# A change to a kernel

A Trainium2 kernel in raw Bass. Each change is traced through the code before it is run; then its result is given, and at the end why.

## The inputs

From the reference program:

~~~python
kernel_name = 'mk_perceiver_d2_seqx_r4_4034c3'
~~~

The reference program's inputs, by name, type and shape:

~~~text
x: float32 [2, 64, 1024]
ctx_4096: float32 [2, 1024, 1024]
L0_xattn_W_lin1: float32 [128, 512]
L0_xattn_b_lin1: float32 [128]
L0_xattn_W_lin2: float32 [128, 512]
L0_xattn_b_lin2: float32 [128]
L0_xattn_W_conv1: float32 [64, 128]
L0_xattn_W_conv2: float32 [128, 128]
L0_xattn_W_conv3: float32 [64, 256]
L0_attn_wq: float32 [1024, 1024]
L0_attn_wk: float32 [1024, 1024]
L0_attn_wv: float32 [1024, 1024]
L0_attn_wo: float32 [1024, 1024]
L0_ffn_W_base: float32 [1024, 1024]
L0_ffn_b_base: float32 [1024]
L0_ffn_W_gate: float32 [8, 1024]
L0_ffn_W_thr: float32 [1024]
L0_ffn_b_thr: float32 [1]
L0_ffn_A_w: float32 [8, 16, 1024]
L0_ffn_B_w: float32 [8, 1024, 16]
L1_xattn_Wq: float32 [1024, 4096]
L1_xattn_Wk: float32 [1024, 512]
L1_xattn_Wv: float32 [1024, 512]
L1_xattn_Wo: float32 [4096, 1024]
L1_attn_wq: float32 [4096, 1024]
L1_attn_wk: float32 [1024, 1024]
L1_attn_wv: float32 [1024, 1024]
L1_attn_wo: float32 [1024, 4096]
L1_ffn_router_weight: float32 [64, 1024]
L1_ffn_router_bias: float32 [64]
L1_ffn_expert_bias: float32 [64, 1024]
~~~

## The kernel

This version passes the check below. Parts that the changes do not touch are left out, as marked.

~~~python
from contextlib import ExitStack
import concourse.bass as bass
from concourse import mybir
F32 = mybir.dt.float32
F16 = mybir.dt.float16
I32 = mybir.dt.int32
U32 = mybir.dt.uint32
ALU = mybir.AluOpType
ACT = mybir.ActivationFunctionType
AX = mybir.AxisListType
P = 128
B, C, N = 2, 64, 1024
NBLK = N // P
METHODS = 4
KW = 10
# ... lines 16 to 20 left out
HALF = BP // 2
# ... lines 22 to 28 left out
KT = N // P
KV = N + C
CHUNK = 4096
SLOTS = 3
CTX_OPEN = 28
ARENA = 19616
H0 = 2
WEIGHTS = (["aq0", "aq1", "ak0", "ak1", "av0", "av1", "ao0", "ao1", "base0", "base1"]
           + [f"xq{i}" for i in range(8)] + ["xk", "xv"] + [f"xo{i}" for i in range(8)]
           + [f"sq{i}" for i in range(8)] + ["sk0", "sk1", "sv0", "sv1"] + [f"so{i}" for i in range(8)])
# ... lines 39 to 45 stand in the diff
KVT = 9
SPLIT_FROM = WEIGHTS.index("base0")
SPLIT = WEIGHTS[SPLIT_FROM:]
PARTS = 4
PART = CHUNK // PARTS
WSCALE = 256.0
def build(nc, a, out):
    ctx = ExitStack()
    with ctx:
        def sb(name, shape, dt):
            return ctx.enter_context(nc.sbuf_tensor(name, shape, dt))
        def sem(name):
            return ctx.enter_context(nc.semaphore(name))
        def dram(name, shape, dt=F32):
            return nc.dram_tensor(name, shape, dt, kind="Internal").ap()
        x = sb("x", [P, N], F32)
        ident = sb("ident", [P, P], F32)
# ... lines 63 to 113 left out
        def place(n, *dims):
            lo = spot[0]
            spot[0] += n
            assert spot[0] <= ARENA, spot[0]
            return arena[:, lo:lo + n]
        def heads(ap, n):
            return ap.rearrange("p (h n) -> p h n", n=n)
# ... lines 121 to 123 left out
        aq, ak, av, rot = place(N), place(N), place(N), place(N)
# ... lines 125 to 128 left out
        wgate = place(KT * GATES).rearrange("p (k n) -> p k n", k=KT)
        lora_b, bbase = place(N), place(N)
        gates, lora, loraT, bthr = place(GATES + 1), place(P), place(P), place(1)
        spot[0] = common
        sq = place(4 * N)
        soT = heads(sq, P)
        xqT = place(4 * N).rearrange("p (b h n) -> p b h n", b=B, h=32)
        sqT = heads(arena[:, common + 4 * N:common + 8 * N], P)
        shared = spot[0]
        vlat = place(512)
        xp = place(2 * KV).rearrange("p (k n) -> p k n", k=2)
# ... lines 140 to 147 stand in the diff
        wroute = place(KT * 64).rearrange("p (k n) -> p k n", k=KT)
        ebias, rbias = place(N), place(64)
        route = place(5 * 64).rearrange("p (k n) -> p k n", k=5)
        rT = place(P)
        xqTs = xqT.rearrange("p b h n -> p (b h n)").bitcast(F16).rearrange("p (z b h n) -> p z b h n", z=2, b=B, h=32)
        vlats = vlat.bitcast(F16).rearrange("p (z n) -> p z n", z=2)
        xpTs = xpT.rearrange("p k t n -> p k (t n)").bitcast(F16).rearrange("p k (z t n) -> p k z t n", z=2, t=KVT)
        soTs = sq.bitcast(F16).rearrange("p (z h n) -> p z h n", z=2, h=32)
        gsum = sb("gsum", [P, 2, 4, 4], F32)
        xsum = sb("xsum", [P, 2, 8], F32)
# ... lines 158 to 183 left out
        hTs = wlin[:].rearrange("p w l n -> p (w l n)").bitcast(F16).rearrange("p (z k n) -> p z k n", z=2, k=KT)
# ... lines 185 to 194 left out
        ps_s = ctx.enter_context(nc.psum_tensor("ps_s", [P, 2, 2, 512], F32))
        ps_pt = ctx.enter_context(nc.psum_tensor("ps_pt", [P, 2, 512], F32))
        ps_o = ctx.enter_context(nc.psum_tensor("ps_o", [P, 512], F32))
        ps_vh = ctx.enter_context(nc.psum_tensor("ps_vh", [P, 512], F32))
# ... lines 199 to 204 left out
        y_ps = (ps_vh[:], ps_f)
        x_bank = (ps_o, ps_vh)
        proj_bank = (ps_o[:], ps_h)
        keys_d = dram("keys_d", (64, P))
        feat_d = [dram(f"feat_d{l}", (P, N)) for l in range(2)]
        sorted_d = [dram(f"sorted_d{r}", (METHODS * N, C)) for r in range(RUNS)]
        names = ("xk_lo xk_hi ctx0_lo ctx0_hi xv_in ctx1_in ctx2_in ctx3_in x_in ident_in coord_in const_in vchain minmax_ready minmax_all pow_ready pow_done ln_ready feat_out0 "
                 "keyT_ps keycol_ready keys_out keyrow_in keyrow_free rank_ready fnT_ps fnT_ev "
                 "fsr_in fsT_ps fsT_ev fc_in fh_ready wp_ps wp_ev c16_ready c32_ready hc_ps hc_ready "
                 "counted key_ready fsp_ready stats_ready ctx_ps ctx_ev "
                 "wp_low xt_ready s_done y_done t_done att_done hrow_ev o_done row_max sub_done exp_done row_sum recip_ready norm_done "
# ... lines 216 to 224 stand in the diff
        slot_in = [sem(f"slot_in{i}") for i in range(SLOTS)]
        ctx_place = {"xk": ring[:, 0, :], "ctx0": ring[:, 2, :], "xv": ring[:, 1, :],
                     "ctx1": vals[:, NBLK:2 * NBLK, :].rearrange("p k n -> p (k n)"),
                     "ctx2": arena[:, fs_off:fs_off + CHUNK], "ctx3": ring[:, 2, :]}
        SPLITS = ["xk", "ctx1", "xv", "ctx2", "ctx3"]
        spare_at = {"xk": hc_off, "xv": mx_off, "ctx1": fsr_off, "ctx2": fsr_off + N, "ctx3": o_off}
# ... lines 231 to 252 left out
        def split_parts(nm):
            c = SPLIT.index(nm)
            if c < SPLIT.index("xo0"):
                lo = high_spot + CHUNK // 2 * (c % 2)
                high = arena[:, lo:lo + CHUNK // 2]
            elif nm == "xo0":
                high = arena[:, 0:CHUNK // 2]
            else:
                high = keysT[:].rearrange("p h n -> p (h n)")[:, CHUNK // 2 * (c % 4):CHUNK // 2 * (c % 4 + 1)]
            slot = ring[:, loads[nm][0], :]
            low = slot.bitcast(F16).rearrange("p (q z n) -> p q z n", q=PARTS, z=2)[:, :, 0, :]
            return high.bitcast(F16).rearrange("p (q n) -> p q n", q=PARTS), low, slot.rearrange("p (q n) -> p q n", q=PARTS)
# ... lines 265 to 292 left out
        def _(sp):
            def first_parts(part):
                for nm in FIRST[0:2]:
                    c = slice(CHUNK // 2 * part, CHUNK // 2 * (part + 1))
                    sp.dma_start(ctx_place[nm][:, c], a["wstream"][stream_row[nm]][:, c]).then_inc(S[f"{nm}_{('lo', 'hi')[part]}"], 16)
            sp.dma_start(coord, a["coords"]).then_inc(S["coord_in"], 16)
            sp.dma_start(x[:], a["x"]).then_inc(S["x_in"], 16)
            sp.dma_start(ident[:], a["ident"]).then_inc(S["ident_in"], 16)
            first_parts(0)
            for dst, src in ((lower[:], "lower"),
# ... lines 303 to 305 left out
                sp.dma_start(dst, a[src]).then_inc(S["const_in"], 16)
# ... lines 307 to 318 left out
            def centres_in(r):
# ... lines 320 to 329 left out
                for t in range(2):
                    for h in range(2):
                        src = feat_d[layer]
# ... lines 333 to 401 left out
        def xt_body(pool, u):
# ... lines 403 to 410 left out
            for f in range(2):
# ... lines 412 to 415 left out
                dst = xt[:, u % 2, :, KW * HALF * f:KW * HALF * (f + 1)].rearrange("p t (n k) -> p t n k", k=KW)
# ... lines 417 to 422 left out
        def _(pool):
# ... lines 424 to 475 left out
            def split_kv(lo, hi):
                for i in range(lo, hi):
                    raw, low, high = kv_tile(i)
                    if i:
                        pool.wait_ge(S["kv_split"], i)
                    nc.gpsimd.tensor_copy(kv_tmp, raw).then_inc(S["kv_hi"], 1)
                    pool.wait_ge(S["kv_hi"], i + 1)
                    nc.gpsimd.tensor_tensor(low, raw, kv_tmp, ALU.subtract).then_inc(S["kv_lo"], 1)
                    pool.wait_ge(S["kv_lo"], i + 1)
                    nc.gpsimd.tensor_copy(high, kv_tmp).then_inc(S["kv_split"], 1)
# ... lines 486 to 532 left out
        def sorted_transposes(pe, r, q):
# ... lines 534 to 542 left out
            for k in range(4):
                src = fsp[r][:, 4 * h + k, 128 * t:128 * t + 128]
# ... lines 545 to 547 left out
        def _(pe):
# ... lines 549 to 593 left out
            def scores(u, par, layer):
# ... lines 595 to 605 left out
                for half in range(2):
# ... lines 607 to 609 left out
                    for g in range(4):
                        for k in range(2):
                            for j in range(4):
# ... lines 613 to 615 left out
                                for hb in range(2):
                                    xs = xt[64 * hb:64 * hb + 64, par, k, TROWS * a:TROWS * (a + 1)]
                                    c0 = 32 * (2 * g + k)
# ... lines 619 to 621 left out
            def values(u, par, layer, i):
# ... lines 623 to 629 left out
                bank = y_bank[i % 2]
                for jj in range(per):
                    a = per * i + jj
                    for hl in range(2):
                        for qd in (0, 2, 1, 3):
                            hb, k = divmod(qd, 2)
# ... lines 636 to 647 left out
            def attend(u, par, layer):
# ... lines 649 to 653 left out
                for g in range(4):
                    for j in range(4):
                        a, c0 = tile_at(layer, g, j), P * g + 32 * j
# ... lines 657 to 734 left out
            norms = [0]
            def transpose_tokens(n):
                for h in range(2):
                    pe.wait_ge(S["hn_ready"], 2 * n + h + 1)
                    for k in range(4):
                        mm = nc.tensor.transpose(ps_pt[:, h, k * P:(k + 1) * P], hn[:, (4 * h + k) * P:(4 * h + k + 1) * P], ident[:])
                    mm.then_inc(S["hT_ps"], 1)
                norms[0] = n
            def token_tiles():
                for k in range(KT):
                    if k % 4 == 0:
                        pe.wait_ge(S["hT_ev"], 2 * min(norms[0], 2) + k // 4 + 1)
# ... lines 747 to 753 stand in the diff
                w = chunk(pe, nm)
                bank = bank_for(nm)
                for k in token_tiles():
                    mm = nc.tensor.matmul(bank, hT[:, k, :], w[:, k, :], start=k == 0, stop=k == KT - 1)
                mm.then_inc(S["proj_ps"], 1)
            def split_terms(nm, stationary, emit):
                c = SPLIT.index(nm)
                high, low, _ = split_parts(nm)
                for part in range(PARTS):
                    pe.wait_ge(S["wide_lo"], PARTS * c + part + 1)
                    emit(part, stationary[0], high[:, part], True)
                    emit(part, stationary[0], low[:, part], True)
                pe.wait_ge(S["hT_lo"], 2 * norms[0])
                for part in range(PARTS):
                    emit(part, stationary[1], high[:, part], False)
            def project_split(nm):
                bank = bank_for(nm)
                pe.wait_ge(S["hT_hi"], 2 * norms[0])
                count = [0]
                def emit(part, l, w, first):
                    for k in range(2 * part, 2 * part + 2):
                        count[0] += 1
                        mm = nc.tensor.matmul(bank, l[:, k, :], w[:, 512 * (k % 2):512 * (k % 2) + 512],
                                              start=count[0] == 1, stop=count[0] == 3 * KT)
# ... lines 778 to 783 stand in the diff
                    mm = nc.tensor.matmul(bank[:, 0:cols], hT[:, k, :], w[:, k, :], start=k == 0, stop=k == KT - 1)
# ... lines 785 to 795 stand in the diff
                mm.then_inc(S["turn_ps"], 1)
            def group_scores(n):
                if n >= 2:
                    pe.wait_ge(S["g_masked"], n - 1)
                bank = ps_s[:, 0, n % 2]
# ... lines 801 to 816 left out
            def group_outputs(n):
                pe.wait_ge(S["g_tev"], n + 1)
                if n >= AGROUPS + 2:
                    pe.wait_ge(S["g_olo"], n - 1 - AGROUPS)
                elif n >= 2:
                    pe.wait_ge(S["g_oev"], n - 1)
                bank = proj_bank[n % 2]
# ... lines 824 to 833 left out
            def output_split(names, j):
                c = SPLIT.index(names[j])
                high, low, _ = split_parts(names[j])
                last = j == len(names) - 1
                for h, k in [(h, k) for h in range(2) for k in range(4)] if last else [(h, k) for k in range(4) for h in range(2)]:
                    pe.wait_ge(S["wide_lo"], PARTS * c + k + 1)
# ... lines 840 to 844 left out
                    if last and (h, k) == (0, 3):
                        mm.then_inc(S["y0_ps"], 1)
                mm.then_inc(S["y_ps"] if last else S["w_used"], 1)
            def output_chunk(names, j, oT):
# ... lines 849 to 853 left out
                for h, k in [(h, k) for h in range(2) for k in range(4)] if last else [(h, k) for k in range(4) for h in range(2)]:
# ... lines 855 to 857 left out
                    if last and (h, k) == (0, 3):
                        mm.then_inc(S["y0_ps"], 1)
                mm.then_inc(S["y_ps"] if last else S["w_used"], 1)
            def groups(lo, hi, names, oT, values):
                per = (hi - lo) // len(names)
                def map_chunk(n):
                    if n >= lo and (n - lo) % per == per - 1:
                        pe.wait_ge(*((S["g_olo"], n + 1 - AGROUPS) if n >= AGROUPS else (S["g_oev"], n + 1)))
# ... lines 866 to 869 left out
                pe.wait_ge(S["proj_ev"], PROJ.index(values) + 1)
# ... lines 871 to 885 left out
            pe.wait_ge(S["turn_ev"], 4)
# ... lines 887 to 890 left out
            for h in range(2):
                pe.wait_ge(S["hT_hi"], 2 * norms[0])
                count = [0]
                def emit(part, l, w, first):
                    for k in range(2 * part, 2 * part + 2):
                        count[0] += 1
                        mm = nc.tensor.matmul(y_ps[h], l[:, k, :], w[:, 512 * (k % 2):512 * (k % 2) + 512],
                                              start=count[0] == 1, stop=False, skip_group_check=True)
                        if count[0] == 3 * KT:
                            mm.then_inc(S["w_used"], 1)
                split_terms(f"base{h}", (hTs[:, 0], hTs[:, 1]), emit)
            pe.wait_ge(S["gate_ready"], 1)
            nc.tensor.transpose(ps_pt[:, 0, 0:P], lora, ident[:]).then_inc(S["gateT_ps"], 1)
            pe.wait_ge(S["gateT_ev"], 1)
            for h in range(2):
                nc.tensor.matmul(y_ps[h], loraT, lora_b[:, 512 * h:512 * h + 512], start=False, stop=True, skip_group_check=True)\
# ... lines 907 to 931 stand in the diff
                if n >= 2:
                    pe.wait_ge(S["t_exp"], n - 1)
                else:
                    pe.wait_ge(S["x_ready"], 2)
                qh, ql = (xqTs[:, z, b, 8 * h + 2 * g:8 * h + 2 * g + 2, :].rearrange("p h n -> p (h n)") for z in range(2))
                for i, (l, part) in enumerate(((qh, 1), (qh, 0), (ql, 1))):
# ... lines 938 to 941 left out
                mm.then_inc(S["t_s"], 1)
            def tail_scores(c):
                if c >= 2:
                    pe.wait_ge(S["tail_ev"], c - 1)
                for n in range(8 * c, 8 * c + 8):
                    b, h, g = n // 16, n // 4 % 4, n % 4
                    qh, ql = (xqTs[:, z, b, 8 * h + 2 * g:8 * h + 2 * g + 2, :].rearrange("p h n -> p (h n)") for z in range(2))
                    for i, (l, part) in enumerate(((qh, 1), (qh, 0), (ql, 1))):
                        lo = 2 * N + 64 * part
                        mm = nc.tensor.matmul(x_bank[c % 2][:, 64 * (n % 8):64 * (n % 8) + 64], l, keys16[:, h, b, lo:lo + 64],
# ... lines 952 to 958 stand in the diff
                    if j == 2 and n >= 2:
                        pe.wait_ge(S["t_olo"], n - 1)
                    for k in range(4 * j, min(4 * j + 4, KVT)):
                        lo, hi = k * P, min(k * P + P, KV)
                        if k == KVT - 1 and n >= XTILES // 2:
                            lo = hi - P
                        dst = ps_pt[:, j, (k % 4) * P:(k % 4 + 1) * P] if j < 2 else x_bank[n % 2][0:hi - lo, P:2 * P]
                        mm = nc.tensor.transpose(dst, xp[:, n % 2, lo:hi], ident[:])
                    mm.then_inc(S["t_t"], 1)
            def x_outputs(n):
                b, h, g = n // 16, n // 4 % 4, n % 4
                hb = slice(h * P, (h + 1) * P)
                pe.wait_ge(S["t_plo"], 3 * n + 3)
                for k in range(KVT):
                    if k < KVT - 1:
                        (vl, vh), (ph, pl) = (vals16[:, NBLK * b + k, 512 * z:512 * z + 512] for z in range(2)), (xpTs[:, n % 2, z, k, :] for z in range(2))
# ... lines 975 to 1007 stand in the diff
            small_product("route", wroute, 64)
            pe.wait_ge(S["route_ready"], 1)
            nc.tensor.transpose(ps_pt[0:64, 0, 0:P], route[:, 4, :], ident[:]).then_inc(S["routeT_ps"], 1)
            pe.wait_ge(S["routeT_ev"], 1)
            for h in range(2):
                mm = nc.tensor.matmul(y_ps[h], rT[0:64, :], ebias[0:64, 512 * h:512 * h + 512], start=True, stop=True)
            mm.then_inc(S["y_ps"], 1)
        @block.scalar
        def _(act):
            for h in range(2):
                act.wait_ge(S["fnT_ps"], h + 1)
                nc.scalar.copy(fn[:, 4 * h:4 * h + 4, :], ps_f.rearrange("p (k c) -> p k c", k=4)).then_inc(S["fnT_ev"], 1)
            def ctx_out(lo, hi):
                for g in range(lo, hi):
                    c, j = divmod(g, 8)
                    act.wait_ge(S["ctx_ps"], g + 1)
                    if j < 4:
                        lo_ = (c // 2) * KV + (c % 2) * 512
                        dst = keysT[:, j, lo_:lo_ + 512]
                    else:
                        dst = vals[:, 4 * c + j - 4, :]
                    if c == 0:
                        nc.scalar.copy(dst, ctx_bank(g)).then_inc(S["ctx_ev"], 1)
                    else:
                        nc.scalar.activation(dst, ctx_bank(g), ACT.Copy, scale=1.0 / WSCALE).then_inc(S["ctx_ev"], 1)
# ... lines 1033 to 1040 left out
            def sorted_out(r, q):
# ... lines 1042 to 1045 left out
                nc.scalar.copy(fs[r % 2][:, t, 5 + 512 * h:5 + 512 * h + 512], sorted_bank(r, q)).then_inc(S["fsT_ev"], 1)
            def high_parts(lo, hi):
                for n in range(lo, hi):
                    nm, k = SPLITS[n // KT], n % KT
                    if k == 0:
                        if nm[0] == "c":
                            act.wait_ge(S[nm + "_in"], 16)
                        act.wait_ge(S["ctx_ps"], 4 if nm == "xk" else 8 if nm == "xv" else 1)
                        if nm == "ctx3":
                            act.wait_ge(S["keyT_ps"], 1)
                        if nm[0] == "x":
                            w = ctx_place[nm]
                            nc.scalar.activation(w, w, ACT.Copy, scale=WSCALE).then_inc(S["scaled"], 1)
                            act.wait_ge(S["scaled"], 1 + (nm == "xv"))
                    if k >= 2:
                        act.wait_ge(S["lo_done"], n - 1)
                    nc.scalar.copy(pair(nm, k)[0], raw_tile(nm, k)).then_inc(S["hi_done"], 1)
            done = 0
            for g in range(CTX_OPEN - 1):
                ctx_out(g, g + 1)
                if g == 4:
                    act.wait_ge(S["keyT_ps"], 1)
                    nc.scalar.copy(keycol, ps_f[0:64, 0:P]).then_inc(S["keycol_ready"], 1)
# ... lines 1069 to 1102 left out
            def exponentials(u):
                act.wait_ge(S["sub_done"], u + 1)
                pr = p_sb[:, u % 2, :, 0:TROWS]
                nc.scalar.activation(pr, pr, ACT.Exp, scale=0.125).then_inc(S["exp_done"], 1)
            def probs_out(u):
# ... lines 1108 to 1110 left out
                nc.scalar.copy(pt_sb, pt_bank).then_inc(S["pt_ev"], 1)
            def rows_out(u):
# ... lines 1113 to 1116 left out
                nc.scalar.copy(h_sb[:, 0:w], h_bank[:, 0:w]).then_inc(S["hrow_ev"], 1)
# ... lines 1118 to 1142 left out
            def tokens_out(n):
                if n < 2 or n == 4:
                    for h in range(2):
                        act.wait_ge(S["hT_ps"], 2 * n + h + 1)
                        nc.scalar.copy(hT[:, 4 * h:4 * h + 4, :], heads(ps_pt[:, h], P)).then_inc(S["hT_ev"], 1)
                if n in (1, 2, 3):
                    for h in range(2):
                        act.wait_ge(S["hT_ps"], 2 * n + h + 1)
                        nc.scalar.copy(hTs[:, 0, 4 * h:4 * h + 4, :], heads(ps_pt[:, h], P)).then_inc(S["hT_hi"], 1)
            def split_high(nm, lo=0, hi=PARTS):
                s, v = loads[nm]
                high, _, raw = split_parts(nm)
# ... lines 1155 to 1158 left out
                for q in range(lo, hi):
                    nc.scalar.activation(high[:, q], raw[:, q], ACT.Copy, scale=WSCALE).then_inc(S["wide_hi"], 1)
            def proj_out(nm, dst, rows=P):
                g = PROJ.index(nm)
                act.wait_ge(S["proj_ps"], g + 1)
                w = dst.shape[-1] if len(dst.shape) == 2 else 512
# ... lines 1165 to 1170 stand in the diff
                    nc.scalar.copy(dst, src).then_inc(S["proj_ev"], 1)
            def turn_out(nm, dst):
                n = TURNS.index(nm)
                act.wait_ge(S["turn_ps"], n + 1)
                src = ps_pt[:, n % 2]
                src = src.rearrange("p (h b n) -> p h b n", h=4, b=B) if len(dst.shape) == 4 else heads(src, P)
                nc.scalar.copy(dst, src).then_inc(S["turn_ev"], 1)
            def group_exp(n, scale):
# ... lines 1179 to 1184 left out
            def group_turn_out(n):
# ... lines 1186 to 1188 left out
                nc.scalar.copy((gpT if n < AGROUPS else spT)[:, n % 2], heads(ps_pt[:, n % 2], P)).then_inc(S["g_tev"], 1)
            def group_out(n):
                act.wait_ge(S["g_pv"], n + 1)
                if n < AGROUPS:
                    q = slice(64 * (n % 2), 64 * (n % 2) + 64)
                    dst = aoT[q, 4 * (n // 2):4 * (n // 2) + 4, :]
                    src = heads(proj_bank[n % 2][q, :], P)
                else:
                    dst = soTs[:, 0, 4 * (n - AGROUPS):4 * (n - AGROUPS) + 4, :]
                    src = heads(proj_bank[n % 2], P)
                nc.scalar.copy(dst, src).then_inc(S["g_oev"], 1)
# ... lines 1200 to 1225 left out
            proj_out("gates", gates[:, 0:GATES])
            act.wait_ge(S["gate_max"], 1)
            nc.scalar.activation(tiny[:, 8:16], gates[:, 128:136], ACT.Exp, bias=tiny[:, 1:2], accum_out=tiny[:, 2:3])
            nc.scalar.activation(tiny[:, 4:5], tiny[:, 3:4], ACT.Exp, scale=-1.0).then_inc(S["gate_exp"], 1)
            split_high("xq0")
            act.wait_ge(S["gateT_ps"], 1)
            nc.scalar.copy(loraT, ps_pt[:, 0, 0:P]).then_inc(S["gateT_ev"], 1)
# ... lines 1233 to 1243 stand in the diff
            def x_exp(n):
# ... lines 1245 to 1250 stand in the diff
                nc.scalar.activation(xp[:, k, N:KV], xtail[:, n, :], ACT.Exp, bias=xsum[:, k, 3:4],
                                     scale=root, accum_out=xsum[:, k, 5:6]).then_inc(S["t_exp"], 1)
            def x_turn_out(n):
                for j in range(3):
                    m = 3 * n + j
                    if j == 0 and n >= 2:
                        act.wait_ge(S["t_pv"], n - 1)
                    act.wait_ge(S["t_t"], m + 1)
                    if j < 2:
                        nc.scalar.copy(xpTs[:, n % 2, 0, 4 * j:4 * j + 4, :], heads(ps_pt[:, j], P)).then_inc(S["t_tev"], 1)
# ... lines 1261 to 1271 stand in the diff
            tail_out(0)
            x_exp(0)
# ... lines 1274 to 1284 stand in the diff
                split_high(f"xo{i}")
            split_high("sq0")
# ... lines 1287 to 1304 stand in the diff
            act.wait_ge(S["route_max"], 1)
            nc.scalar.activation(route[:, 1, :], route[:, 1, :], ACT.Exp, bias=tiny[:, 1:2], accum_out=tiny[:, 2:3])\
                .then_inc(S["route_exp"], 1)
            act.wait_ge(S["routeT_ps"], 1)
            nc.scalar.copy(rT[0:64, :], ps_pt[0:64, 0, 0:P]).then_inc(S["routeT_ev"], 1)
        @block.vector
        def _(dve):
            chain = [0]
            def link(ins):
                chain[0] += 1
                ins.then_inc(S["vchain"], 1)
                dve.wait_ge(S["vchain"], chain[0])
# ... lines 1317 to 1340 left out
            V.tensor_scalar(f0, x[:], small[:, 0:1], small[:, 2:3], ALU.subtract, ALU.mult).then_inc(S["ln_ready"], 1)
# ... lines 1342 to 1362 left out
            for bit in range(9, 0, -1):
                low = (1 << bit) - 1
# ... lines 1365 to 1386 left out
            sv = spread.rearrange("p i m n -> p (i m n)")
# ... lines 1388 to 1480 left out
            def run_output(r):
                layer, b = divmod(r, B)
                O = OUTC[layer]
                if layer:
                    dve.wait_ge(S["fsp_ready"], RUNS if b else 1)
                    raw, dst = arena[:, mxw[r]:mxw[r] + N], f2[b]
# ... lines 1487 to 1573 left out
            def split_low(nm, lo=0, hi=PARTS):
                c = SPLIT.index(nm)
                high, low, raw = split_parts(nm)
# ... lines 1577 to 1585 left out
            def layer_norm(n):
                for h in range(2):
                    c = slice(512 * h, 512 * h + 512)
                    if n:
                        dve.wait_ge(S["y_ps"] if h else S["y0_ps"], n)
                        if n == 1:
                            V.tensor_tensor(x[:, c], x[:, c], y_ps[h], ALU.add).then_inc(S["x_ready"] if h else S["x_half"], 1)
                        else:
                            V.scalar_tensor_tensor(x[:, c], y_ps[h], 1.0 / WSCALE, x[:, c], ALU.mult, ALU.add)\
                                .then_inc(S["x_ready"] if h else S["x_half"], 1)
                        dve.wait_ge(S["x_ready"] if h else S["x_half"], n)
# ... lines 1597 to 1606 left out
            def group_max(n, mask, scale):
# ... lines 1608 to 1617 left out
                V.tensor_scalar(gsum[:, k, 1, :], gsum[:, k, 0, :], -scale, None, ALU.mult).then_inc(S["g_negmax"], 1)
            def group_recip(n):
                dve.wait_ge(S["g_exp"], n + 1)
                V.reciprocal(gsum[:, n % 2, 3, :], gsum[:, n % 2, 2, :]).then_inc(S["g_recip"], 1)
            def group_low(n):
                dve.wait_ge(S["g_oev"], n + 1)
                z = [soTs[:, i, 4 * (n - AGROUPS):4 * (n - AGROUPS) + 4, :] for i in range(2)]
                V.tensor_tensor(z[1], heads(proj_bank[n % 2], P), z[0], ALU.subtract).then_inc(S["g_olo"], 1)
# ... lines 1626 to 1643 left out
            for i, v in enumerate((aq, ak)):
                dve.wait_ge(S["proj_ev"], 2 * i + 2)
# ... lines 1646 to 1653 left out
                V.tensor_tensor(v3, v3, r3, ALU.add).then_inc(S["rope_ready"], 1)
                dve.wait_ge(S["rope_ready"], i + 1)
# ... lines 1656 to 1662 left out
            dve.wait_ge(S["proj_ev"], PROJ.index("gates") + 1)
            link(V.tensor_reduce(tiny[:, 0:1], gates[:, 128:136], AX.X, ALU.max))
            link(V.tensor_scalar(tiny[:, 1:2], tiny[:, 0:1], -1.0, None, ALU.mult))
            V.tensor_tensor(tiny[:, 3:4], gates[:, 136:137], bthr, ALU.add).then_inc(S["gate_max"], 1)
            dve.wait_ge(S["gate_exp"], 1)
# ... lines 1668 to 1670 left out
            link(V.tensor_scalar(tiny[:, 7:8], tiny[:, 7:8], 0.125, None, ALU.mult))
            link(V.tensor_scalar(tiny[:, 8:16], tiny[:, 8:16], tiny[:, 5:6], tiny[:, 7:8], ALU.mult, ALU.subtract))
            link(V.tensor_scalar(tiny[:, 8:16], tiny[:, 8:16], 0.0, None, ALU.max))
            link(V.tensor_reduce(tiny[:, 16:17], tiny[:, 8:16], AX.X, ALU.add))
            link(V.tensor_scalar(tiny[:, 17:18], tiny[:, 16:17], 0.0, None, ALU.is_equal))
            link(V.tensor_tensor(tiny[:, 18:19], tiny[:, 16:17], tiny[:, 17:18], ALU.add))
            link(V.reciprocal(tiny[:, 19:20], tiny[:, 18:19]))
            link(V.tensor_scalar(tiny[:, 24:32], tiny[:, 8:16], tiny[:, 19:20], 2.0 * WSCALE, ALU.mult, ALU.mult))
            V.tensor_tensor(heads(lora, 16), heads(gates[:, 0:128], 16), tiny[:, 24:32].unsqueeze(2).broadcast_to([P, 8, 16]),
                            ALU.mult).then_inc(S["gate_ready"], 1)
# ... lines 1681 to 1707 stand in the diff
                dve.wait_ge(S["t_s"], n + 1)
                link(V.tensor_reduce(xsum[:, k, 0:1], ps_s[:, k].rearrange("p g n -> p (g n)"), AX.X, ALU.max))
                V.tensor_scalar(xsum[:, k, 3:4], xsum[:, k, 0:1], tailmax[:, n:n + 1], -root, ALU.max, ALU.mult)\
                    .then_inc(S["t_max"], 1)
            def tail_max(c):
# ... lines 1713 to 1724 stand in the diff
            for c in range(1, 4):
# ... lines 1726 to 1732 stand in the diff
                    if j < 2:
                        z = [xpTs[:, n % 2, i, 4 * j:4 * j + 4, :] for i in range(2)]
                        src = heads(ps_pt[:, j], P)
                    else:
                        q = slice(64 * (n // 16), 64 * (n // 16) + 64)
                        z = [xpTs[q, n % 2, i, 8, :] for i in range(2)]
                        src = x_bank[n % 2][q, P:2 * P]
                    V.tensor_tensor(z[1], src, z[0], ALU.subtract).then_inc(S["t_plo"], 1)
            def x_low(n):
                b, h, g = n // 16, n // 4 % 4, n % 4
# ... lines 1743 to 1759 stand in the diff
            layer_norm(3)
            tokens_low(3)
            for c in range(SPLIT.index("sq1"), SPLIT.index("so0")):
                split_low(SPLIT[c])
            dve.wait_ge(S["late2_in"], LATE2)
            groups(AGROUPS, AGROUPS + SGROUPS, samebatch, root, [f"so{i}" for i in range(8)])
            layer_norm(4)
            dve.wait_ge(S["proj_ev"], PROJ.index("route") + 1)
            link(V.tensor_tensor(route[:, 1, :], route[:, 0, :], rbias, ALU.add))
            link(V.tensor_reduce(tiny[:, 0:1], route[:, 1, :], AX.X, ALU.max))
            V.tensor_scalar(tiny[:, 1:2], tiny[:, 0:1], -1.0, None, ALU.mult).then_inc(S["route_max"], 1)
# ... lines 1771 to 1778 left out
            dve.wait_ge(S["y_ps"], 5)
# ... lines 1780 to 1856 left out
~~~

## The check

Each version is built for the chip and then run in the instruction-level simulator with its race detector on. The run must end, and the outputs must be finite and agree with the reference within bounds. A version can fail by a data race, a semaphore race, a deadlock, NaN or inf, wrong values, a read of memory that it has not written, or a refusal by the build. The simulator fills memory that was never written with NaN and refuses most reads of bytes that still belong to an earlier tile.

## Change 1, to the kernel above

~~~diff
--- before.py
+++ after.py
@@ -39,7 +39,8 @@
 PROJ = (["aq0", "aq1", "ak0", "ak1", "av0", "av1", "gates"] + [f"xq{i}" for i in range(8)] + ["xk", "xv"]
         + [f"sq{i}" for i in range(8)] + ["sk0", "sk1", "sv0", "sv1", "route"])
 GATES = 128 + 8 + 1
-TURNS = (["aq0", "aq1", "ak0", "ak1"] + [f"xq{i}" for i in range(8)] + [f"sq{i}" for i in range(8)] + ["sk0", "sk1"])
+TURNS = ["aq0", "aq1", "ak0", "ak1"]
+LOWED = [f"xq{i}" for i in range(8)] + ["xk", "xv"]
 AGROUPS = 4
 SGROUPS = 8
 XTILES = 32
@@ -140,8 +141,9 @@
         xpT = place(2 * KVT * P).rearrange("p (k t n) -> p k t n", k=2, t=KVT)
         xtail = heads(place(XTILES * 64), 64)
         tailmax = place(XTILES)
+        xrow = place(2 * P).rearrange("p (k n) -> p k n", k=2)
         spot[0] = shared
-        sk, sv, skT = place(N), place(N), heads(place(N), P)
+        sv, skT = place(N), heads(place(N), P)
         sp_ = place(2 * 512).rearrange("p (k h n) -> p k h n", k=2, h=4)
         spT = place(2 * 512).rearrange("p (k h n) -> p k h n", k=2, h=4)
         samebatch = place(P)
@@ -216,9 +218,9 @@
                  "y_ev pt_ev h_read feat_ready feat_out h3_ps x1_ready x_ready out_done "
                  "late_in late2_in hn_ready hT_ps hT_ev scaled hi_done lo_done w_used proj_ps proj_ev rope_ready turn_ps turn_ev "
                  "g_s g_masked g_max g_negmax g_exp g_recip g_norm g_t g_tev g_pv g_oev tail_ps tail_ev tail_max "
-                 "t_s t_max t_exp t_norm t_t t_tev t_pv t_oev y0_ps y_ps x_half gate_max gate_exp gate_ready gateT_ps gateT_ev "
+                 "t_s t_max t_exp t_t t_tev t_pv t_oev y0_ps y_ps x_half gate_max gate_exp gate_ready gateT_ps gateT_ev "
                  "route_max route_exp route_ready routeT_ps routeT_ev dchain "
-                 "wide_hi wide_lo hT_hi hT_lo t_olo g_olo kv_hi kv_lo kv_split xq_lo lat_lo t_plo t_recip").split()
+                 "wide_hi wide_lo hT_hi hT_lo t_olo g_olo kv_hi kv_lo kv_split proj_lo t_plo t_recip t_row_ev t_ot").split()
         S = {n: sem(n) for n in names}
         scattered = [sem(f"scattered{r}") for r in range(RUNS)]
         g01_in = [sem(f"g01_in{b}") for b in range(B)]
@@ -747,7 +749,9 @@
                     yield k
             def bank_for(nm):
                 g = PROJ.index(nm)
-                if g >= 2:
+                if g >= 2 and PROJ[g - 2] in LOWED:
+                    pe.wait_ge(S["proj_lo"], LOWED.index(PROJ[g - 2]) + 1)
+                elif g >= 2:
                     pe.wait_ge(S["proj_ev"], g - 1)
                 return proj_bank[g % 2]
             def project_tokens(nm):
@@ -778,6 +782,24 @@
                         if count[0] == 3 * KT:
                             mm.then_inc(S["proj_ps"], 1)
                 split_terms(nm, (hTs[:, 0], hTs[:, 1]), emit)
+            def project_turned(nm):
+                bank = bank_for(nm)
+                pe.wait_ge(S["hT_hi"], 2 * norms[0])
+                high, low, _ = split_parts(nm)
+                for d in range(4):
+                    out = bank[:, d * P:(d + 1) * P]
+                    for k in range(KT):
+                        c0 = 512 * (k % 2) + d * P
+                        if d == 0 and k % 2 == 0:
+                            pe.wait_ge(S["wide_lo"], PARTS * SPLIT.index(nm) + k // 2 + 1)
+                        nc.tensor.matmul(out, high[:, k // 2, c0:c0 + P], hTs[:, 0, k, :], start=k == 0, stop=False)
+                        nc.tensor.matmul(out, low[:, k // 2, c0:c0 + P], hTs[:, 0, k, :], start=False, stop=False)
+                    if d == 0:
+                        pe.wait_ge(S["hT_lo"], 2 * norms[0])
+                    for k in range(KT):
+                        c0 = 512 * (k % 2) + d * P
+                        mm = nc.tensor.matmul(out, high[:, k // 2, c0:c0 + P], hTs[:, 1, k, :], start=False, stop=k == KT - 1)
+                mm.then_inc(S["proj_ps"], 1)
             def small_product(nm, w, cols):
                 bank = bank_for(nm)
                 for k in token_tiles():
@@ -785,11 +807,8 @@
                 mm.then_inc(S["proj_ps"], 1)
             def turn(nm, src):
                 n = TURNS.index(nm)
-                pe.wait_ge(S["proj_ev"] if nm[0] != "a" else S["rope_ready"],
-                           PROJ.index(nm) + 1 if nm[0] != "a" else 1 + ("ak" in nm))
-                if nm[:2] == "xq" and int(nm[2:]) >= 2:
-                    pe.wait_ge(S["xq_lo"], int(nm[2:]) - 1)
-                elif n >= 2:
+                pe.wait_ge(S["rope_ready"], 1 + ("ak" in nm))
+                if n >= 2:
                     pe.wait_ge(S["turn_ev"], n - 1)
                 for k in range(4):
                     mm = nc.tensor.transpose(ps_pt[:, n % 2, k * P:(k + 1) * P], src[:, k * P:(k + 1) * P], ident[:])
@@ -907,25 +926,10 @@
                     .then_inc(S["y_ps"] if h else S["y0_ps"], 1)
             transpose_tokens(2)
             for i in range(8):
-                project_split(f"xq{i}")
-                if i:
-                    turn(f"xq{i - 1}", sq[:, 512 * (i - 1):512 * i])
-            turn("xq7", sq[:, 512 * 7:512 * 8])
-            bank = bank_for("xk")
-            high, low, _ = split_parts("xk")
-            for h in range(4):
-                for k in range(KT):
-                    if h == 0:
-                        pe.wait_ge(S["wide_lo"], PARTS * SPLIT.index("xk") + k // 2 + 1)
-                    c0 = 512 * (k % 2) + h * P
-                    wh, wl = high[:, k // 2, c0:c0 + P], low[:, k // 2, c0:c0 + P]
-                    for i, (l, r) in enumerate(((wh, hTs[:, 0, k, :]), (wh, hTs[:, 1, k, :]), (wl, hTs[:, 0, k, :]))):
-                        mm = nc.tensor.matmul(bank[:, h * P:(h + 1) * P], l, r, start=(k, i) == (0, 0), stop=(k, i) == (KT - 1, 2))
-            mm.then_inc(S["proj_ps"], 1)
+                project_turned(f"xq{i}")
+            project_turned("xk")
             project_split("xv")
-            pe.wait_ge(S["proj_ev"], PROJ.index("xv") + 1)
-            pe.wait_ge(S["lat_lo"], 2)
-            pe.wait_ge(S["xq_lo"], 8)
+            pe.wait_ge(S["proj_lo"], len(LOWED))
             pe.wait_ge(S["kv_split"], 32)
             def x_scores(n):
                 b, h, g = n // 16, n // 4 % 4, n % 4
@@ -952,7 +956,7 @@
                                               start=i == 0, stop=i == 2)
                 mm.then_inc(S["tail_ps"], 1)
             def x_turn(n):
-                pe.wait_ge(S["t_norm"], n + 1)
+                pe.wait_ge(S["t_exp"], n + 1)
                 for j in range(3):
                     if n:
                         pe.wait_ge(S["t_plo"], 3 * n - 2 + j)
@@ -975,33 +979,36 @@
                     else:
                         q = slice(64 * b, 64 * b + 64)
                         (vh, vl), (ph, pl) = (vlats[q, z, :] for z in range(2)), (xpTs[q, n % 2, z, k, :] for z in range(2))
-                    for i, (l, r) in enumerate(((vh, ph), (vh, pl), (vl, ph))):
-                        mm = nc.tensor.matmul(x_bank[n % 2][:, 0:P], l[:, hb], r, start=(k, i) == (0, 0), stop=(k, i) == (KVT - 1, 2))
+                    for i, (l, r) in enumerate(((ph, vh), (ph, vl), (pl, vh))):
+                        mm = nc.tensor.matmul(x_bank[n % 2][:, 0:P], l, r[:, hb], start=(k, i) == (0, 0), stop=(k, i) == (KVT - 1, 2))
                 mm.then_inc(S["t_pv"], 1)
             tail_scores(0)
             x_scores(0)
             x_scores(1)
             for c in range(1, 4):
                 tail_scores(c)
-            for n in range(XTILES):
-                x_turn(n)
+            def x_out_turn(n):
+                pe.wait_ge(S["t_row_ev"], n + 1)
+                nc.tensor.transpose(x_bank[n % 2][:, 2 * P:3 * P], xrow[:, n % 2, :], ident[:]).then_inc(S["t_ot"], 1)
+            for n in range(XTILES + 2):
+                if n == 0:
+                    pe.wait_ge(S["tail_ev"], 4)
+                if n >= 2:
+                    x_out_turn(n - 2)
+                if n < XTILES:
+                    x_turn(n)
                 if n + 2 < XTILES:
                     x_scores(n + 2)
-                x_outputs(n)
+                if 1 <= n <= XTILES:
+                    x_outputs(n - 1)
             pe.wait_ge(S["t_olo"], XTILES)
             for j in range(8):
                 output_chunk([f"xo{i}" for i in range(8)], j, soT)
             transpose_tokens(3)
-            for i in range(8):
-                project_split(f"sq{i}")
-                if i:
-                    turn(f"sq{i - 1}", sq[:, 512 * (i - 1):512 * i])
-            turn("sq7", sq[:, 512 * 7:512 * 8])
-            for nm in ("sk0", "sk1", "sv0"):
-                project_split(nm)
-            turn("sk0", sk[:, 0:512])
-            turn("sk1", sk[:, 512:N])
-            pe.wait_ge(S["turn_ev"], len(TURNS))
+            for nm in [f"sq{i}" for i in range(8)] + ["sk0", "sk1"]:
+                project_turned(nm)
+            project_split("sv0")
+            pe.wait_ge(S["proj_ev"], PROJ.index("sk1") + 1)
             groups(AGROUPS, AGROUPS + SGROUPS, [f"so{i}" for i in range(8)], soT, "sv1")
             transpose_tokens(4)
             pe.wait_ge(S["late2_in"], LATE2)
@@ -1165,6 +1172,8 @@
                 src = proj_bank[g % 2][0:rows, 0:w]
                 if len(dst.shape) == 4:
                     src = src.rearrange("p (h b n) -> p h b n", h=dst.shape[1], b=dst.shape[2])
+                elif len(dst.shape) == 3:
+                    src = heads(src, dst.shape[2])
                 if nm in SPLIT:
                     nc.scalar.activation(dst, src, ACT.Copy, scale=1.0 / WSCALE).then_inc(S["proj_ev"], 1)
                 else:
@@ -1233,11 +1242,8 @@
             tokens_out(2)
             split_high("xq1")
             for i in range(8):
-                proj_out(f"xq{i}", sq[:, 512 * i:512 * i + 512])
-                if i:
-                    turn_out(f"xq{i - 1}", xqTs[:, 0, :, 4 * (i - 1):4 * i, :].rearrange("p b h n -> p h b n"))
+                proj_out(f"xq{i}", xqTs[:, 0, :, 4 * i:4 * i + 4, :].rearrange("p b h n -> p h b n"))
                 split_high(SPLIT[SPLIT.index("xq0") + i + 2])
-            turn_out("xq7", xqTs[:, 0, :, 28:32, :].rearrange("p b h n -> p h b n"))
             proj_out("xk", keys16[:, :, :, 2 * N + 64:2 * N + 128])
             proj_out("xv", vlats[:, 0, :])
             root = float(P) ** -0.5
@@ -1245,6 +1251,7 @@
                 act.wait_ge(S["t_max"], n + 1)
                 if n >= 2:
                     act.wait_ge(S["t_t"], 3 * n - 3)
+                    act.wait_ge(S["t_recip"], n - 1)
                 k = n % 2
                 nc.scalar.activation(xp[:, k, 0:N], ps_s[:, k].rearrange("p g n -> p (g n)"), ACT.Exp, bias=xsum[:, k, 3:4],
                                      scale=root, accum_out=xsum[:, k, 4:5])
@@ -1261,11 +1268,16 @@
                     else:
                         q = slice(64 * (n // 16), 64 * (n // 16) + 64)
                         nc.scalar.copy(xpTs[q, n % 2, 0, 8, :], x_bank[n % 2][q, P:2 * P]).then_inc(S["t_tev"], 1)
+            def x_rows_out(n):
+                act.wait_ge(S["t_pv"], n + 1)
+                act.wait_ge(S["t_recip"], n + 1)
+                nc.scalar.activation(xrow[:, n % 2, :], x_bank[n % 2][:, 0:P], ACT.Copy, scale=xsum[:, n % 2, 7:8])\
+                    .then_inc(S["t_row_ev"], 1)
             def x_out(n):
                 b, h, g = n // 16, n // 4 % 4, n % 4
-                act.wait_ge(S["t_pv"], n + 1)
+                act.wait_ge(S["t_ot"], n + 1)
                 h0 = 8 * h + 2 * g
-                nc.scalar.copy(soTs[:, 0, h0:h0 + 2, 64 * b:64 * b + 64], heads(x_bank[n % 2][:, 0:P], 64)).then_inc(S["t_oev"], 1)
+                nc.scalar.copy(soTs[:, 0, h0:h0 + 2, 64 * b:64 * b + 64], heads(x_bank[n % 2][:, 2 * P:3 * P], 64)).then_inc(S["t_oev"], 1)
             def tail_out(c):
                 act.wait_ge(S["tail_ps"], c + 1)
                 nc.scalar.copy(xtail[:, 8 * c:8 * c + 8, :], heads(x_bank[c % 2][:], 64)).then_inc(S["tail_ev"], 1)
@@ -1274,11 +1286,15 @@
             for c in range(1, 4):
                 tail_out(c)
             act.wait_ge(S["tail_ev"], 4)
-            for n in range(XTILES):
-                x_turn_out(n)
+            for n in range(XTILES + 2):
+                if n >= 2:
+                    x_out(n - 2)
                 if n + 1 < XTILES:
                     x_exp(n + 1)
-                x_out(n)
+                if n < XTILES:
+                    x_turn_out(n)
+                if 1 <= n <= XTILES:
+                    x_rows_out(n - 1)
                 if 4 <= n < 4 + PARTS:
                     split_high("xo0", n - 4, n - 3)
             for i in range(1, 8):
@@ -1287,18 +1303,13 @@
             tokens_out(3)
             split_high("sq1")
             for i in range(8):
-                proj_out(f"sq{i}", sq[:, 512 * i:512 * i + 512])
-                if i:
-                    turn_out(f"sq{i - 1}", sqT[:, 4 * (i - 1):4 * i, :])
+                proj_out(f"sq{i}", sqT[:, 4 * i:4 * i + 4, :])
                 split_high(SPLIT[SPLIT.index("sq0") + i + 2])
-            turn_out("sq7", sqT[:, 28:32, :])
-            proj_out("sk0", sk[:, 0:512])
+            proj_out("sk0", skT[:, 0:4, :])
             split_high("sv0")
-            proj_out("sk1", sk[:, 512:N])
+            proj_out("sk1", skT[:, 4:8, :])
             split_high("sv1")
             proj_out("sv0", sv[:, 0:512])
-            turn_out("sk0", skT[:, 0:4, :])
-            turn_out("sk1", skT[:, 4:8, :])
             groups(AGROUPS, AGROUPS + SGROUPS, root, "sv1", sv[:, 512:N], [f"so{i}" for i in range(8)])
             tokens_out(4)
             proj_out("route", route[:, 0, :])
@@ -1681,27 +1692,27 @@
             split_low("xq0")
             layer_norm(2)
             tokens_low(2)
-            def x_query_low(i):
-                n = TURNS.index(f"xq{i}")
-                dve.wait_ge(S["turn_ev"], n + 1)
-                z = [xqTs[:, j, :, 4 * i:4 * i + 4, :].rearrange("p b h n -> p h b n") for j in range(2)]
-                V.tensor_tensor(z[1], ps_pt[:, n % 2].rearrange("p (h b n) -> p h b n", h=4, b=B), z[0], ALU.subtract)\
-                    .then_inc(S["xq_lo"], 1)
-            def latents_low(nm):
+            def project_low(nm):
                 g = PROJ.index(nm)
                 dve.wait_ge(S["proj_ev"], g + 1)
+                src = proj_bank[g % 2].rearrange("p (h b n) -> p h b n", h=4, b=B)
                 if nm == "xk":
                     z = [keys16[:, :, :, lo:lo + 64] for lo in (2 * N + 64, 2 * N)]
-                    src = proj_bank[g % 2].rearrange("p (h b n) -> p h b n", h=4, b=B)
+                elif nm == "xv":
+                    z, src = [vlats[:, j, :] for j in range(2)], proj_bank[g % 2]
                 else:
-                    z, src = [vlats[:, j, :] for j in range(2)], proj_bank[g % 2]
-                V.scalar_tensor_tensor(z[1], src, 1.0 / WSCALE, z[0], ALU.mult, ALU.subtract).then_inc(S["lat_lo"], 1)
+                    i = int(nm[2:])
+                    z = [xqTs[:, j, :, 4 * i:4 * i + 4, :].rearrange("p b h n -> p h b n") for j in range(2)]
+                if nm != "xv":
+                    V.scalar_tensor_tensor(z[1][:, :, 0], src[:, :, 0], 1.0 / WSCALE, z[0][:, :, 0], ALU.mult, ALU.subtract)
+                    z, src = [v[:, :, 1] for v in z], src[:, :, 1]
+                V.scalar_tensor_tensor(z[1], src, 1.0 / WSCALE, z[0], ALU.mult, ALU.subtract).then_inc(S["proj_lo"], 1)
             split_low("xq1")
             for i in range(8):
+                project_low(f"xq{i}")
                 split_low(SPLIT[SPLIT.index("xq0") + i + 2])
-                x_query_low(i)
-            latents_low("xk")
-            latents_low("xv")
+            project_low("xk")
+            project_low("xv")
             root = float(P) ** -0.5
             def x_max(n):
                 k = n % 2
@@ -1713,12 +1724,13 @@
                 dve.wait_ge(S["tail_ev"], c + 1)
                 V.tensor_reduce(tailmax[:, 8 * c:8 * c + 8], xtail[:, 8 * c:8 * c + 8, :], AX.X, ALU.max)\
                     .then_inc(S["tail_max"], 1)
-            def x_norm(n):
+            def x_recip(n):
                 k = n % 2
                 dve.wait_ge(S["t_exp"], n + 1)
                 link(V.tensor_tensor(xsum[:, k, 6:7], xsum[:, k, 4:5], xsum[:, k, 5:6], ALU.add))
-                link(V.reciprocal(xsum[:, k, 7:8], xsum[:, k, 6:7]))
-                V.tensor_scalar(xp[:, k, :], xp[:, k, :], xsum[:, k, 7:8], None, ALU.mult).then_inc(S["t_norm"], 1)
+                if n >= 2:
+                    dve.wait_ge(S["t_row_ev"], n - 1)
+                V.reciprocal(xsum[:, k, 7:8], xsum[:, k, 6:7]).then_inc(S["t_recip"], 1)
             tail_max(0)
             dve.wait_ge(S["tail_max"], 1)
             x_max(0)
@@ -1726,7 +1738,6 @@
                 tail_max(c)
             dve.wait_ge(S["tail_max"], 4)
             x_max(1)
-            x_norm(0)
             def x_probs_low(n):
                 for j in range(3):
                     dve.wait_ge(S["t_tev"], 3 * n + j + 1)
@@ -1743,17 +1754,17 @@
                 h0 = 8 * h + 2 * g
                 dve.wait_ge(S["t_oev"], n + 1)
                 z = [soTs[:, i, h0:h0 + 2, 64 * b:64 * b + 64] for i in range(2)]
-                V.tensor_tensor(z[1], heads(x_bank[n % 2][:, 0:P], 64), z[0], ALU.subtract).then_inc(S["t_olo"], 1)
-            x_probs_low(0)
-            for n in range(1, XTILES):
-                x_norm(n)
-                if n + 1 < XTILES:
-                    x_max(n + 1)
-                x_probs_low(n)
-                x_low(n - 1)
+                V.tensor_tensor(z[1], heads(x_bank[n % 2][:, 2 * P:3 * P], 64), z[0], ALU.subtract).then_inc(S["t_olo"], 1)
+            for n in range(XTILES + 2):
+                if n >= 2:
+                    x_low(n - 2)
+                if n < XTILES:
+                    x_recip(n)
+                    x_probs_low(n)
+                if n + 2 < XTILES:
+                    x_max(n + 2)
                 if 8 <= n < 8 + PARTS:
                     split_low("xo0", n - 8, n - 7)
-            x_low(XTILES - 1)
             for i in range(1, 8):
                 split_low(f"xo{i}")
             split_low("sq0")
~~~

### Trace

1. Hunks in order.
- TURNS is cut to four names; LOWED names xq0..xq7, xk, xv.
- Arena: `xrow = place(2 * P)` is added after `tailmax`; `sk` goes from the list that restarts at `shared`.
- Semaphores: `t_norm`, `xq_lo`, `lat_lo` leave; `proj_lo`, `t_row_ev`, `t_ot` enter.
- PE: `bank_for` waits `proj_lo`; `project_turned` is new; `turn` is shortened; the xq, xk, sq, sk products come out turned.
- PE x phase: `x_turn` waits `t_exp`; `x_outputs` swaps its operands; `x_out_turn` writes columns 256:384 of `x_bank`; the loop is staggered over 34 trips.
- ACT: a 3-D case in `proj_out`, direct turned copies, a `t_recip` wait in `x_exp`, `x_rows_out`, `x_out` on new columns, a staggered loop.
- DVE: `project_low`, `x_recip` for `x_norm`, `x_low` on new columns, a staggered loop.

2. `project_turned`, d = 0..3: `out = bank[:, d*P:(d+1)*P]`, each with its own `start=k == 0`. The Trainium skill's PSUM page says `first_mm` clears bits over the bank but keeps data, so does d = 1 spoil d = 0? No: group d is complete (`stop=k == KT - 1`) before d + 1 starts. Both operands are fp16 [128,128], and the result is [feature, token]. The destination `xqTs[:, 0, :, 4i:4i+4, :]`, rearranged to p h b n, matches the (h b n) source. `wide_lo` waits at d = 0 cover k//2 = 0..3, and `hT_lo` precedes the second half.

3. Banks of `proj_bank`. xq1 (g = 8) follows gates (g = 6, not in LOWED): `proj_ev` 7. xq2 follows xq0: `proj_lo` 1. sq0 follows xk: 9. sq1 follows xv: 10. sq2 follows sq0 through `proj_ev`. DVE reads after `proj_ev` g+1, so ACT and DVE do not share the bank at once. `project_low(xq_i)` precedes `split_low` of name i+2, whose high half follows ACT's `proj_out(xq_i)`; PE needs neither in the reverse order. Closed.

4. The x loop, trip 0. `tail_ev` 4 is waited on. `x_turn(0)` needs `t_exp` 1, from `x_exp(0)` before the loop. `x_scores(2)` needs `t_exp` 1. DVE runs `x_recip(0)`, `x_probs_low(0)`, then `x_max(2)` needing `t_s` 3. ACT runs `x_exp(1)` needing `t_max` 2, set before the loop. `ps_pt` last held the tokens of norm 2, whose readers signalled `hT_hi` and `hT_lo`.

5. Trip 1: `x_turn(1)` waits `t_plo` 1..3 and `x_outputs(0)` waits `t_plo` 3. ACT's `x_exp(2)` waits `t_max` 3, `t_t` 3, `t_recip` 1, all from trip 0. `x_rows_out(0)` waits `t_pv` 1 and `t_recip` 1. No cycle.

6. Trip 10: PE `x_out_turn(8)` waits `t_row_ev` 9, which ACT gives in trip 9 after `t_pv` 9, from `x_outputs(8)` in PE trip 9. Then `x_turn(10)` at j = 2 waits `t_olo` 9: DVE `x_low(8)` opens its trip 10 after `t_oev` 9, from `x_out(8)` after `t_ot` 9, already issued. `x_recip(10)` waits `t_row_ev` 9. Trips 32 and 33 finish tiles 30 and 31 on all three engines. No deadlock.

7. Does PE write an `x_bank` while it is read? Tile n writes 128:256 after `t_olo` n-1, then 0:128 after `t_plo` 3n+3, then 256:384 after `t_row_ev` n+1. Each wait follows the last ACT or DVE read of that bank. `xrow[n%2]` is rewritten after `x_out(n-2)` waited on the transpose. `xsum` columns 4 and 5 are guarded by `t_recip`, column 7 by `t_row_ev`, column 3 by the `t_exp` wait in `x_recip`.

8. Arithmetic: `ph` as stationary and `vh` as moving give [query, d]. The row sum is per query partition, so the scale `xsum[:, k, 7:8]` fits, and the transpose restores [d, query]. For the last k both operands take the same slice `q`. The ScalarE page allows a [128,1] scale. Closed.

9. Space, in words of the arena; `place` asserts `spot[0] <= ARENA`, 19616. `shared` = common + 4096 (`sq`) + 4096 (`xqT`) = common + 8192.
- Old x list: 512 + 2176 + 2304 + 2048 + 32 = 7072.
- Old self list: 3072 + 1024 + 1024 + 128 + 512 + 1024 + 64 + 320 + 128 = 7296.
- The old version built, so common + 8192 + 7296 <= 19616, giving common <= 4128.
- New x list: 7072 + 256 = 7328. New self list: 6272.
- The new x list needs common <= 19616 - 15520 = 4096.
So the peak grows by 32 words, 128 bytes, although `sk` is gone: the two lists overlay each other, and removing `sk` does not pay for `xrow`.

10. Is common above 4096? The defining lines 121 to 123 are left out. ARENA less the old self peak is 4128 = 4 * 1024 + 32, and `tiny` is used up to column 32 (`tiny[:, 24:32]`) in the gate stage and used again in the route stage, as an item in the common part would be. If ARENA was cut to the old peak, common is 4128 and the new peak is 4128 + 15520 = 19648, above 19616 by 32 words: the assert in `place` fires at `xrow`. If common is 4096 or less, it fits. The residue points to the tight case without proving it.

11. Second effect of the same move: `samebatch` goes from shared + 5120 (inside old `xtail`, 4992..7040) to shared + 4096, and `wroute` to 4224..4736, both inside `xpT` (2688..4992). Their loads are counted by `late2_in`, and the wait in front of those DMAs is left out. A guard on the last use of `xtail` alone would no longer be enough, since `xpT` is read until the last `x_outputs`. This stays open and would come after the build.

12. Self phase: `groups` reads `sqT` and `skT` after `proj_ev` of sk1, which counts all earlier copies. `ps_pt` was freed by `hT_lo` 6, waited on inside the products. Closed.

13. Weighing: synchronisation and arithmetic of the x phase close on printed lines. The remaining faults are the arena bound (met first, at build, by 32 words if common is 4128) and the possible DMA overlap with `xpT`. The forecast is a refusal by the build at the arena assert, with real doubt because `common` is not printed.

Verdict before the run: the build refuses it (chance of passing: 46 in 100).

### Result

The version passed the check. It also gave the right result on a Trainium2 chip.

## Why change 1 passed

A near version failed with a data race:

~~~text
PsumBankConflict: PSUM bank conflict (core 0): PE WRITE(ps_o) and the earlier Activation READ(ps_o) both use PSUM bank 6, partitions 0-31, and nothing orders them: the earlier instruction is Activation instruction #768 and engine PE is only synchronized with Activation instructions through #767.
Prior Instruction I-14140 : ACT TensorCopy wait:S[tail_ps]>=3 out=[dt.float32@arena_set+16256:[[19616, 128], [1, 512]]] in=[dt.float32@ps_o_set:[[512, 128], [1, 512]]]  update:S[tail_ev]++1
[cut]
~~~

From that version to this one:

~~~diff
--- before.py
+++ after.py
@@ -992,4 +992,6 @@
                 nc.tensor.transpose(x_bank[n % 2][:, 2 * P:3 * P], xrow[:, n % 2, :], ident[:]).then_inc(S["t_ot"], 1)
             for n in range(XTILES + 2):
+                if n == 0:
+                    pe.wait_ge(S["tail_ev"], 4)
                 if n >= 2:
                     x_out_turn(n - 2)
~~~

The weak point is the switch from `t_norm` to `t_exp` in `x_turn`. The old wait reached `x_norm(0)`, which DVE issued after `dve.wait_ge(S["tail_max"], 4)`. That wait implied that all four tail copies had finished reading `x_bank`. `t_exp` 1 comes from `x_exp(0)`, which ACT issues before `tail_out(1)` to `tail_out(3)`. PE's own wait in `tail_scores(3)` reaches only `tail_ev` 2.

The new `pe.wait_ge(S["tail_ev"], 4)` at `n == 0` restores the order. In the near version it is missing, and the message names the ACT copy with `wait:S[tail_ps]>=3`, which is `tail_out(2)` reading `ps_o`. The PE write is likely the k = 8 transpose of `x_turn(0)` into `x_bank[0]`, the first write to `ps_o` after the tail products. Tile 1 does not need the new wait: `x_turn(1)` waits `t_exp` 2, and ACT issues `x_exp(1)` only after its own `act.wait_ge(S["tail_ev"], 4)`, so `tail_out(3)` has finished reading `ps_vh` by then.

The rule is in the message and in the Trainium skill's PSUM page: two engines on one bank and quadrant must be ordered.

The arena fits. The message puts `tail_out(2)`'s output at 16256 in elements, so `xtail` starts at 15232, `shared` is 10240 and `common` 2048. The new peak is 17568 of 19616.

The trace in hindsight. Step 10 went wrong, and step 13 built on it. "If ARENA was cut to the old peak, common is 4128" turned an upper bound into a likely value. The printed code gives only `assert spot[0] <= ARENA`, so 4128 was the most `common` could be. That `tiny` stands in the common part of the arena was also assumed; no printed line says so. The bound could not support a refusal.

Step 4 recorded "`tail_ev` 4 is waited on" without asking what needed it. Step 7 claimed that each wait follows the last ACT or DVE read of the bank, but checked only reads by the tiles of the x loop. Setting `x_exp(0)` before `tail_out(1)` against the removed `t_norm` chain would have shown that this one wait carries the first trip.

Step 11's overlap is real: `samebatch` and `wroute` now lie where `xpT` was, and `ebias` reaches into it too. The passing version has that layout and ran without a race; the wait before those loads is not printed.

To carry over. When a wait on a late stage is replaced by one on an earlier stage, list every read the old chain ordered indirectly, above all the readers before the loop of PSUM banks that the first trip overwrites. An upper bound on an unprinted offset is not evidence that space runs out.
